# A change to a kernel

A Trainium2 kernel in Tile for eight cores. Each change is traced through the code before it is run; then its result is given, and at the end why.

## The inputs

From the reference program:

~~~python
kernel_name = 'mk_cond_seq_d2_seqx_r4_d7d582'
~~~

The reference program's inputs, by name, type and shape, before any split over the cores:

~~~text
x: bfloat16 [2, 1024, 256]
cond_1024: bfloat16 [2, 256]
L0_cond_W_mod: bfloat16 [256, 1536]
L0_cond_b_mod: bfloat16 [1536]
L0_cond_W_qkv: bfloat16 [256, 3072]
L0_cond_W_out: bfloat16 [1024, 256]
L0_cond_b_out: bfloat16 [256]
L0_cond_W1: bfloat16 [256, 1024]
L0_cond_b1: bfloat16 [1024]
L0_cond_W2: bfloat16 [1024, 256]
L0_cond_b2: bfloat16 [256]
L1_cond_norm_g: bfloat16 [256]
L1_cond_norm_b: bfloat16 [256]
L1_cond_Wq: bfloat16 [256, 256]
L1_cond_bq: bfloat16 [256]
L1_cond_Wk: bfloat16 [256, 256]
L1_cond_bk: bfloat16 [256]
L1_cond_Wv: bfloat16 [256, 256]
L1_cond_bv: bfloat16 [256]
L1_cond_emb_W: bfloat16 [256, 512]
L1_cond_emb_b: bfloat16 [512]
L1_cond_sn_g: bfloat16 [256]
L1_cond_sn_b: bfloat16 [256]
L1_cond_out_W: bfloat16 [256, 256]
L1_cond_out_b: bfloat16 [256]
~~~

## The kernel

This version passes the check below. Parts that the changes do not touch are left out, as marked.

~~~python
from contextlib import ExitStack
from concourse import bass, mybir
from concourse.libnrt import get_dma_mask_from_physical, logical_to_physical_core_id
from concourse.masks import make_identity
BF = mybir.dt.bfloat16
F32 = mybir.dt.float32
ALU = mybir.AluOpType
ACTF = mybir.ActivationFunctionType
AX = mybir.AxisListType
ET = mybir.EngineType
GROUP = [list(range(8))]
EPS = 1e-5
SET_LN_EXP, SET_GELU, SET_SILU = 6, 10, 18
# ... lines 14 to 16 left out
def kernel(tc, ins, outs):
    nc = tc.nc
    with ExitStack() as ctx:
        const = ctx.enter_context(tc.sbuf_pool(name="const", bufs=1))
        wk = ctx.enter_context(tc.sbuf_pool(name="wk", bufs=2))
        ctx.enter_context(tc.manual_schedule())
        P = lambda shape, dt, name: const.tile(shape, dt, name=name)
        dma = nc.sync.dma_start
        def load_table(i):
            nc.scalar.add_instruction(mybir.InstLoadActFuncSet(
                name=nc.get_next_instruction_name(), engine=ET.Activation, act_func_set_id=i))
# ... lines 28 to 31 left out
        ident = P([128, 128], BF, "ident")
        make_identity(nc, ident[:])
        bm = P([128, 8], F32, "bm")
        nc.gpsimd.memset(bm[:], 1.0)
        nc.gpsimd.affine_select(out=bm[:], in_=bm[:], compare_op=ALU.is_ge, fill=0.0, base=0,
                                pattern=[[-16, 8]], channel_multiplier=1)
        nc.gpsimd.affine_select(out=bm[:], in_=bm[:], compare_op=ALU.is_ge, fill=0.0, base=15,
# ... lines 39 to 42 left out
        zero = P([128, 512], BF, "zero")
        nc.vector.memset(zero[:], 0.0)
# ... lines 45 to 54 left out
        load_table(SET_LN_EXP)
# ... lines 56 to 59 left out
        for s in (1, 0, 2):
            dma(out=wqkv[:, s, :, :], in_=wqkv_v[:, :, bass.ds(gidx * 256 + s * 1024, 256)])
# ... lines 62 to 64 left out
        def load_bc(key, src):
            bcr[key] = P([128, 256], BF, "bc_" + key)
            dma(out=bcr[key][:], in_=src.to_broadcast([128, 256]))
# ... lines 68 to 73 left out
        dma(out=xown[:], in_=ins["x"][0, bass.ds(gidx * 256, 256), :].rearrange("(h p) f -> p h f", p=128))
# ... lines 75 to 78 left out
        for nm, n in (("L1_cond_emb_b", 512), ("L1_cond_norm_g", 256), ("L1_cond_norm_b", 256),
                      ("L1_cond_sn_g", 256), ("L1_cond_sn_b", 256), ("L0_cond_b1", 1024), ("L1_cond_bq", 256),
                      ("L1_cond_bv", 256)):
            rows[nm] = RB[:, off:off + n]
            dma(out=RB[0:1, off:off + n], in_=row(nm))
# ... lines 84 to 92 left out
        for nm in ("Wk", "Wv", "Wq", "out_W"):
            lw[nm] = P([128, 2, 256], BF, "l_" + nm)
            dma(out=lw[nm][:], in_=ins["L1_cond_" + nm][:, :].rearrange("(c p) n -> p c n", p=128))
        wall = P([128, 2, 3072], BF, "wall")
        dma(out=wall[:], in_=wqkv_v)
        ones128 = P([128, 128], BF, "ones128")
        nc.vector.memset(ones128[:], 1.0)
# ... lines 100 to 104 left out
        def f_par():
            nc.vector.tensor_reduce(out=par[:], in_=bm[:].rearrange("p (a i) -> p i a", i=2), axis=AX.X, op=ALU.add)
# ... lines 107 to 111 left out
        ga = [P([128, 8, 256], BF, f"ga{h}") for h in range(2)]
        b4_dve = (nc.vector.partition_id() // 4) * 4
        attn = ExitStack()
        ps = attn.enter_context(tc.psum_pool(name="ps", bufs=2))
        S_ = lambda shape=[128, 1024], dt=F32: ps.tile(shape, dt, name="s", tag="s", bufs=2)
        O_ = lambda: ps.tile([128, 2, 512], F32, name="o", tag="o", bufs=1)
        M_ = lambda shape=[128, 512], dt=F32: ps.tile(shape, dt, name="m", tag="m", bufs=2)
        mm = nc.tensor.matmul
        wu = S_()[:, 0:512]
        def warm(n):
            for _ in range(n):
                mm(wu, lhsT=zero[:, 0:128], rhs=zero[:], start=True, stop=True)
# ... lines 124 to 127 left out
        def colmm(out, r, off, first):
            mm(out, lhsT=r[:, off:off + 128], rhs=ones128[:, 0:1], start=first, stop=True, skip_group_check=True)
# ... lines 130 to 134 left out
        def stats(h, gs):
            st = wk.tile([128, 4, 6], F32, name="st")
# ... lines 137 to 140 left out
        def rstd(h):
            nc.scalar.activation(out=rs[:, h, :], in_=mv[:, h, :, 1], func=ACTF.Ln, bias=epsc[:])
            nc.scalar.activation(out=rs[:, h, :], in_=rs[:, h, :], func=ACTF.Exp, scale=-0.5)
        stats(0, [2, 3])
        stats(0, [0, 1])
        pct = O_()
# ... lines 147 to 149 left out
        se = wk.tile([128, 2], F32, name="se")
# ... lines 151 to 153 left out
        nc.vector.tensor_scalar(out=se[:], in0=pc, scalar1=-1.0, scalar2=80.0, op0=ALU.mult, op1=ALU.min)
        nc.scalar.activation(out=se[:], in_=se[:], func=ACTF.Exp)
        warm(4)
        def neg_mr(h):
            nc.vector.scalar_tensor_tensor(out=nmr[:, h, :], in0=mv[:, h, :, 0], scalar=-1.0, in1=rs[:, h, :],
                                           op0=ALU.mult, op1=ALU.mult)
        def norm_dve(h, g):
            nc.vector.tensor_scalar(out=xn[:, h, g, :], in0=xt[:, h, g, :], scalar1=mv[:, h, g, 0:1],
                                    scalar2=rs[:, h, g:g + 1], op0=ALU.subtract, op1=ALU.mult)
        def norm_act(h, g):
            nc.scalar.activation(out=xn[:, h, g, :], in_=xt[:, h, g, :], func=ACTF.Identity,
                                 scale=rs[:, h, g:g + 1], bias=nmr[:, h, g:g + 1])
# ... lines 166 to 169 left out
        nc.vector.tensor_scalar(out=se[:], in0=se[:], scalar1=1.0, scalar2=None, op0=ALU.add)
# ... lines 171 to 173 left out
        nc.vector.tensor_tensor(out=sc_own[:], in0=pc, in1=se[:], op=ALU.mult)
# ... lines 175 to 178 left out
        for j in range(4):
            for c in range(2):
                mm(pm[:, j:j + 1], lhsT=wmod1[:, c, j * 128:(j + 1) * 128], rhs=sc_own[:, c:c + 1],
# ... lines 182 to 184 left out
        nc.vector.tensor_scalar(out=modc[:, 2:4], in0=pm[:, 2:4], scalar1=1.0, scalar2=None, op0=ALU.add)
        def transp(h, c, t):
            for g in range(4):
                nc.tensor.transpose(t[:, g * 128:(g + 1) * 128], xn[:, h, g, c * 128:(c + 1) * 128], ident[:])
        def modulate(h, c, t, eng):
            o = xnT[:, c, h * 512:(h + 1) * 512]
            if eng == "d":
                nc.vector.tensor_scalar(out=o, in0=t[:, 0:512], scalar1=modc[:, 2 + c:3 + c], scalar2=modc[:, c:c + 1],
                                        op0=ALU.mult, op1=ALU.add)
            else:
                nc.scalar.activation(out=o, in_=t[:, 0:512], func=ACTF.Identity, scale=modc[:, 2 + c:3 + c],
                                     bias=modc[:, c:c + 1])
        tE = [M_([128, 512], BF), M_([128, 512], BF)]
# ... lines 198 to 200 left out
        def modpart(c, lo, hi, eng):
            o = xnT[:, c, lo:hi]
            if eng == "d":
                nc.vector.tensor_scalar(out=o, in0=tE[c][:, lo:hi], scalar1=modc[:, 2 + c:3 + c],
                                        scalar2=modc[:, c:c + 1], op0=ALU.mult, op1=ALU.add)
            else:
                nc.scalar.activation(out=o, in_=tE[c][:, lo:hi], func=ACTF.Identity, scale=modc[:, 2 + c:3 + c],
                                     bias=modc[:, c:c + 1])
# ... lines 209 to 211 left out
        ve = wk.tile([128, 4], F32, name="ve4")
        nc.vector.tensor_scalar(out=ve[:], in0=mv[:, 1, :, 1], scalar1=EPS, scalar2=None, op0=ALU.add)
        nc.gpsimd.tensor_tensor(out=rs[:, 1, :], in0=ve[:], in1=mhalf[:, 0:1].to_broadcast([128, 4]), op=ALU.pow)
# ... lines 215 to 219 left out
        def qk(p, s, h, eng="d", part=None):
            key = ("qk", p, s, h)
            if part != 1:
                steps[key] = M_()
            t = steps[key]
            for c in range(2) if part is None else (part,):
                mm(t[:], lhsT=wqkv[:, s, c, p * 128:(p + 1) * 128], rhs=xnT[:, c, h * 512:(h + 1) * 512],
# ... lines 227 to 230 left out
            if eng == "a":
# ... lines 232 to 234 left out
        def vtile(t2, part=None):
            if part != 1:
                steps[t2] = M_()
            t = steps[t2]
            for i in range(2) if part is None else (part,):
                for c in range(2):
                    mm(t[:, i * 256:(i + 1) * 256], lhsT=xnT[:, c, (t2 * 2 + i) * 128:(t2 * 2 + i + 1) * 128],
# ... lines 242 to 252 left out
        NU = len(units)
# ... lines 254 to 256 left out
        def emit_s(u):
            h, p, kt = units[u]
            s = S_()
            for e in range(2):
                r = slice(e * 64, (e + 1) * 64)
                mm(s[:, e * 512:(e + 1) * 512], lhsT=KT[p][r, kt * 128:(kt + 1) * 128],
                   rhs=QT[p][r, h * 512:(h + 1) * 512], start=True, stop=True)
            st_s[u] = s
        def emit_exp(u):
            pe = wk.tile([128, 1024], BF, name="pexp", bufs=5)
            nc.scalar.activation(out=pe[:], in_=st_s.pop(u)[:], func=ACTF.Exp, scale=0.125)
            st_p[u] = pe
        def emit_pv(u):
            h, p, kt = units[u]
            if kt == 0:
                acc[(h, p)] = O_()
            o = acc[(h, p)][:, :, 0:260].rearrange("q e (c d) -> q e c d", c=4)
            for e in range(2):
                for c in range(4):
                    mm(o[:, e, c, :], lhsT=st_p[u][:, e * 512 + c * 128:e * 512 + (c + 1) * 128],
                       rhs=V[:, kt, p * 2 + e, :], start=(kt == 0 and c == 0), stop=(kt == 7), skip_group_check=True)
        rall = P([128, 4, 2, 4], F32, "rall")
        def emit_norm(hp):
            o = acc.pop(hp)[:, :, 0:260].rearrange("q e (c d) -> q e c d", c=4)
            r = rall[:, hp[0] * 2 + hp[1], :, :]
            nc.vector.reciprocal(out=r, in_=o[:, :, :, 64])
            on = wk.tile([128, 4, 2, 64], BF, name="on")
            nc.vector.tensor_tensor(out=on[:].rearrange("q c e d -> q e c d"), in0=o[:, :, :, 0:64],
                                    in1=r.unsqueeze(3).to_broadcast([128, 2, 4, 64]), op=ALU.mult)
            return on
        def emit_send(hp, on, dve=()):
            t = M_([128, 4, 128], BF)
            for c in range(4):
                nc.tensor.transpose(t[:, c, :], on[:, c, :, :].rearrange("q e d -> q (e d)"), ident[:])
            for f in dve:
                f()
            ot = ots[hp[0] * 2 + hp[1]]
            nc.vector.tensor_copy(out=ot[:, bass.ds(b4_dve, 4), :], in_=t[:])
            d = P([128, 8, 128], BF, f"OTr{hp[0]}{hp[1]}")
            OTr[hp] = d
            with tc.collective(replica_groups=GROUP, shared_outs=[d[:]], sems=1) as cc:
                inc = cc.remote_dma_broadcast_einops(d[:], ot[:], remote_sem=cc.sems[0], rearrange="R p S f -> S p R f")
                cc.wait_inc(cc.sems[0], inc, acquire=[d[:]])
        def f_odd_tr():
            ts = [M_([128, 512], BF) for _ in range(2)]
# ... lines 302 to 305 left out
        cols = P([128, 24], F32, "cols")
        colA = P([128, 2], F32, "colA")
        colB = P([128, 2], F32, "colB")
        scm = P([128, 2], F32, "scm")
        colt = {}
        def f_cols0(t):
            for j in range(4):
                colmm(t[:, j:j + 1], bmod, 768 + j * 128, j == 0)
                for c in range(2):
                    mm(t[:, j:j + 1], lhsT=wmod2[:, c, 256 + j * 128:384 + j * 128], rhs=sc_own[:, c:c + 1],
                       start=False, stop=True, skip_group_check=True)
        def f_cols0_ev(t):
            nc.vector.tensor_copy(out=cols[:, 8:10], in_=t[:, 0:2])
            nc.vector.tensor_scalar(out=scm[:], in0=t[:, 2:4], scalar1=1.0, scalar2=None, op0=ALU.add)
        def f_cols1(t):
            first = True
            for i, nm in enumerate(("L1_cond_norm_g", "L1_cond_norm_b", "L1_cond_sn_g", "L1_cond_sn_b")):
                for c in range(2):
                    colmm(t[:, i * 2 + c:i * 2 + c + 1], rows[nm], c * 128, first)
                    first = False
            for j in range(4):
                colmm(t[:, 8 + j:9 + j], rows["L1_cond_emb_b"], j * 128, False)
                for c in range(2):
                    mm(t[:, 8 + j:9 + j], lhsT=embw[:, c, j * 128:j * 128 + 128], rhs=sc_own[:, c:c + 1],
                       start=False, stop=True, skip_group_check=True)
        def f_cols1_ev(t):
            nc.vector.tensor_copy(out=cols[:, 0:8], in_=t[:, 0:8])
            nc.vector.tensor_copy(out=cols[:, 12:16], in_=t[:, 8:12])
            s1p = wk.tile([128, 2], F32, name="s1p")
            nc.vector.tensor_scalar(out=s1p[:], in0=cols[:, 12:14], scalar1=1.0, scalar2=None, op0=ALU.add)
            nc.vector.tensor_tensor(out=colA[:], in0=s1p[:], in1=cols[:, 4:6], op=ALU.mult)
            nc.vector.tensor_tensor(out=colB[:], in0=s1p[:], in1=cols[:, 6:8], op=ALU.mult)
            nc.vector.tensor_tensor(out=colB[:], in0=colB[:], in1=cols[:, 14:16], op=ALU.add)
        brows = {k: v[:] for k, v in bcr.items()}
        gmr = P([128, 2, 256], BF, "gmrows")
        def f_scB():
            nc.vector.tensor_copy(out=scB[:], in_=sc_own[:].unsqueeze(2).to_broadcast([128, 2, 128]))
        def f_brow(i):
            off, k = ((0, "gmsa"), (768, "gmlp"))[i]
            t = M_([128, 256])
            for c in range(2):
                mm(t[:], lhsT=scB[:, c, :], rhs=wmod2[:, c, off:off + 256], start=(c == 0), stop=(c == 1))
            nc.vector.tensor_tensor(out=gmr[:, i, :], in0=t[:], in1=brows["b_" + k], op=ALU.add)
            brows[k] = gmr[:, i, :]
        def f_memga():
            for t in ga:
# ... lines 352 to 355 left out
        res0 = P([128, 2, 256], F32, "res0")
        gb2 = P([128, 256], F32, "gb2")
        gob = P([128, 256], F32, "gob")
        def f_fold_wout(q):
            sl = slice(q * 4, q * 4 + 4)
            nc.vector.tensor_tensor(out=woutb[:, sl, :], in0=wout[:, sl, :],
                                    in1=brows["gmsa"].unsqueeze(1).to_broadcast([128, 4, 256]), op=ALU.mult)
        def f_fold_w2(q):
            sl = slice(q * 4, q * 4 + 4)
            nc.vector.tensor_tensor(out=w2b[:, sl, :], in0=w2[:, sl, :],
                                    in1=brows["gmlp"].unsqueeze(1).to_broadcast([128, 4, 256]), op=ALU.mult)
        def f_resA():
            tmp = wk.tile([128, 256], F32, name="gbo")
            nc.gpsimd.tensor_tensor(out=tmp[:], in0=brows["gmsa"], in1=brows["b_out"], op=ALU.mult)
            nc.gpsimd.tensor_tensor(out=res0[:], in0=xown[:], in1=tmp[:].unsqueeze(1).to_broadcast([128, 2, 256]),
                                    op=ALU.add)
        def f_resB():
            nc.gpsimd.tensor_tensor(out=gb2[:], in0=brows["gmlp"], in1=brows["b2"], op=ALU.mult)
            nc.gpsimd.tensor_tensor(out=gob[:], in0=brows["gate"], in1=brows["out_b"], op=ALU.mult)
        def f_fold_ow():
            nc.gpsimd.tensor_tensor(out=owb[:], in0=lw["out_W"][:],
                                    in1=brows["gate"].unsqueeze(1).to_broadcast([128, 2, 256]), op=ALU.mult)
        x1 = P([128, 2, 256], F32, "x1")
        x2 = P([128, 2, 256], F32, "x2")
        res1 = P([128, 2, 256], F32, "res1")
        res2 = P([128, 2, 256], F32, "res2")
        hT = P([128, 2, 2, 128], BF, "hT")
        gT = P([128, 2, 8, 128], BF, "gT")
        lnv = {}
        def outproj(h, t, ps_=(0, 1)):
            for p in ps_:
# ... lines 387 to 402 stand in the diff
                nc.gpsimd.tensor_tensor(out=r[:], in0=ve[:], in1=mhalf[:, 0:n], op=ALU.pow)
        def ln_rstd(key):
            m, r = lnv[key]
            nc.scalar.activation(out=r[:], in_=m[:, :, 1], func=ACTF.Ln, bias=epsc[:])
            nc.scalar.activation(out=r[:], in_=r[:], func=ACTF.Exp, scale=-0.5)
        def ln_apply(key, src, i=0):
            m, r = lnv[key]
            o = wk.tile([128, 256], BF, name="lno", bufs=4)
            nc.vector.tensor_scalar(out=o[:], in0=src, scalar1=m[:, i, 0:1], scalar2=r[:, i:i + 1], op0=ALU.subtract,
                                    op1=ALU.mult)
            return o
        def transpose2(o, t):
            for c in range(2):
                nc.tensor.transpose(t[:, c, :], o[:, c * 128:(c + 1) * 128], ident[:])
        def evac2(dst, t, sc, sh):
            for c in range(2):
                nc.vector.tensor_scalar(out=dst[:, c, :], in0=t[:, c, :], scalar1=sc[:, c:c + 1],
                                        scalar2=sh[:, c:c + 1], op0=ALU.mult, op1=ALU.add)
        def ff1_bias(t, half):
            for i in range(4):
                k = half * 4 + i
                mm(t[:, i * 128:(i + 1) * 128], lhsT=rows["L0_cond_b1"][:, k * 128:(k + 1) * 128], rhs=ones128[:],
                   start=(i == 0), stop=False, skip_group_check=True)
        def ff1(t, half, h, cs=(0, 1)):
            for i in range(4):
                k = half * 4 + i
                for c in cs:
                    mm(t[:, i * 128:(i + 1) * 128], lhsT=w1[:, c, k * 128:(k + 1) * 128], rhs=hT[:, h, c, :],
                       start=False, stop=(c == 1), skip_group_check=True)
        fl = P([128, 1], F32, "fl")
        fg = P([128, 8, 1], F32, "fg")
        slowi = P([128, 1], mybir.dt.int32, "slowi")
        gt = {}
        def g_local():
            c = wk.tile([128, 32], F32, name="gc")
            ra = rall[:].rearrange("q i e c -> q (i e c)")
            nc.vector.tensor_scalar(out=c[:], in0=ra, scalar1=1.0 / SUM_HI, scalar2=1.0 / SUM_LO, op0=ALU.max, op1=ALU.min)
            nc.vector.tensor_tensor(out=c[:], in0=c[:], in1=ra, op=ALU.is_equal)
            nc.vector.tensor_reduce(out=fl[:], in_=c[:], axis=AX.X, op=ALU.add)
        def g_send():
# ... lines 443 to 452 stand in the diff
                                      max_val=1, skip_runtime_bounds_check_because="written as 0 or 1 by a comparison")
        t0 = {}
        def f_t0_op(p):
            if p == 0:
                t0["po"] = M_([128, 256])
            outproj(0, t0["po"], (p,))
            if p == 1:
                nc.vector.tensor_tensor(out=x1[:, 0, :], in0=t0["po"][:], in1=res0[:, 0, :], op=ALU.add)
                ln_stats("l2_0", [x1[:, 0, :]], "p")
        def f_t0_apply():
            t0["o"] = ln_apply("l2_0", x1[:, 0, :])
        fill = {u: [] for u in range(NU + 1)}
        post = {u: [] for u in range(NU + 1)}
        fill[0] = [f_odd_tr]
        fill[1] = [lambda: qk(0, 1, 1), lambda: vtile(1)]
        fill[3] = [lambda: vtile(2, 0)]
        fill[4] = [lambda: vtile(2, 1), lambda: qk(0, 0, 1, "d", 0)]
        fill[5] = [lambda: qk(0, 0, 1, "d", 1), lambda: vtile(3, 0)]
        fill[6] = [lambda: vtile(3, 1), f_par]
        fill[7] = [f_scB]
        fill[9] = [lambda: qk(1, 1, 0)]
        fill[11] = [lambda: qk(1, 0, 0, "d", 0)]
        fill[12] = [lambda: qk(1, 0, 0, "d", 1)]
        fill[13] = [lambda: qk(1, 1, 1, "d", 0), f_memga]
        fill[14] = [lambda: qk(1, 1, 1, "d", 1)]
        fill[17] = [lambda: qk(1, 0, 1)]
        fill[19] = [lambda: f_brow(0)]
        fill[20] = [f_resA, lambda: f_fold_wout(0)]
        fill[21] = [lambda: f_fold_wout(1)]
        fill[22] = [lambda: f_brow(1)]
# ... lines 483 to 489 stand in the diff
        for u in range(NU + 1):
            if u + 1 < NU:
                emit_s(u + 1)
            if u < NU:
                emit_exp(u)
            new = None
            pre = u == 1 or (u % 8 == 1 and u > 1)
            if pre:
                for f in fill[u]:
                    f()
            for v in pv_at.get(u, [u - 1] if u else []):
                h, p, kt = units[v]
                emit_pv(v)
                if kt == 7:
                    new = ((h, p), emit_norm((h, p)))
# ... lines 505 to 509 left out
            for f in fill[u] if not pre else ():
                f()
        load_table(SET_GELU)
        colt0 = S_()
        pf0 = S_()
        def warma(n, t):
            for _ in range(n):
                mm(t[:, 0:512], lhsT=zero[:, 0:128], rhs=zero[:], start=True, stop=True)
        f_cols0(colt0)
        warma(1, pf0)
        t0t = ps.tile([128, 2, 128], BF, name="o", tag="o", bufs=1)
        emit_send(*pend, dve=[f_t0_apply])
        f_cols0_ev(colt0)
        transpose2(t0["o"], t0t)
        for c in range(2):
            nc.scalar.activation(out=hT[:, 0, c, :], in_=t0t[:, c, :], func=ACTF.Identity, scale=scm[:, c:c + 1],
                                 bias=cols[:, 8 + c:9 + c])
        g_local()
        g_send()
        colt = M_()
        f_cols1(colt)
        f_cols1_ev(colt)
        for half in range(2):
            ff1_bias(pf0[:, half * 512:(half + 1) * 512], half)
        warma(2, colt0)
        for half in range(2):
            ff1(pf0[:, half * 512:(half + 1) * 512], half, 0)
# ... lines 537 to 546 stand in the diff
        xT2 = P([128, 2, 2, 128], BF, "xT2")
        ek = P([128, 2, 256], BF, "ek")
# ... lines 549 to 555 stand in the diff
            transpose2(o, t)
            return t
        def l3_ev(h, t):
            evac2(xT2[:, h, :, :], t, cols[:, 0:2], cols[:, 2:4])
        def k_mm(h):
            pk = T_([128, 2, 128])
            for o in range(2):
                for c in range(2):
                    mm(pk[:, o, :], lhsT=lw["Wk"][:, c, o * 128:(o + 1) * 128], rhs=xT2[:, h, c, :],
                       start=(c == 0), stop=(c == 1))
            return pk
        def k_max(h, pk):
            nm = wk.tile([128, 2], BF, name="nm")
            nc.vector.tensor_reduce(out=nm[:], in_=pk[:], axis=AX.X, op=ALU.max, negate=True)
            dg = wk.tile([128, 2, 128], BF, name="dg")
            nc.vector.tensor_tensor(out=dg[:], in0=ident[:].unsqueeze(1).to_broadcast([128, 2, 128]),
                                    in1=nm[:].unsqueeze(2).to_broadcast([128, 2, 128]), op=ALU.mult)
            nc.vector.tensor_copy(out=cx[:, h, :, 17], in_=nm[:])
            return dg
        def kv_mm(h):
            pkt, pvt = T_([128, 256]), T_([128, 256])
            for c in range(2):
                mm(pkt[:], lhsT=xT2[:, h, c, :], rhs=lw["Wk"][:, c, :], start=(c == 0), stop=False,
                   skip_group_check=True)
            for c in range(2):
                mm(pvt[:], lhsT=xT2[:, h, c, :], rhs=lw["Wv"][:, c, :], start=(c == 0), stop=(c == 1))
            return pkt, pvt
        def k_shift(pkt, dg):
            for o in range(2):
                mm(pkt[:, o * 128:(o + 1) * 128], lhsT=ones128[:], rhs=dg[:, o, :], start=False, stop=(o == 1),
                   skip_group_check=True)
        def v_copy(h, t):
            nc.vector.tensor_copy(out=vv[:, h, :, 0:32], in_=t[:].rearrange("p (a n) -> p a n", a=8))
        def ctx_mm(h):
            t = T_([128, 2, 33])
            for o in range(2):
                for j in range(4):
                    mm(t[j * 32:(j + 1) * 32, o, :], lhsT=ek[:, h, o * 128 + j * 32:o * 128 + (j + 1) * 32],
                       rhs=vv[:, h, o * 4 + j, :], start=(o == 0), stop=True, skip_group_check=True)
            return t
        def ctx_pack(h, t):
            tmp = wk.tile([128, 2, 16], F32, name="cxm")
            nc.vector.tensor_scalar(out=tmp[:], in0=t[:, :, 16:32], scalar1=par[:, 1:2], scalar2=None, op0=ALU.mult)
            nc.vector.tensor_copy(out=cx[:, h, :, 16:17], in_=t[:, :, 32:33])
# ... lines 600 to 609 stand in the diff
            for c in range(2):
                mm(t[:], lhsT=xT2[:, h, c, :], rhs=lw["Wq"][:, c, :], start=False, stop=(c == 1))
            return t
        bc16 = lambda t: t[:].unsqueeze(2).to_broadcast([128, 16, 16])
        def q_sub(t):
            qm = wk.tile([128, 16], F32, name="qm")
            qs = wk.tile([128, 256], F32, name="qs")
            v3 = t[:].rearrange("p (h d) -> p h d", h=16)
            nc.vector.tensor_reduce(out=qm[:], in_=v3, axis=AX.X, op=ALU.max)
            nc.vector.tensor_tensor(out=qs[:].rearrange("p (h d) -> p h d", h=16), in0=v3, in1=bc16(qm), op=ALU.subtract)
            return qs
        def q_fin(h, qs):
            qd = wk.tile([128, 16], F32, name="qd")
            s3 = qs[:].rearrange("p (h d) -> p h d", h=16)
            nc.vector.tensor_reduce(out=qd[:], in_=s3, axis=AX.X, op=ALU.add)
            nc.vector.reciprocal(out=qd[:], in_=qd[:])
            nc.vector.tensor_tensor(out=qn[:, h, :].rearrange("p (h d) -> p h d", h=16), in0=s3, in1=bc16(qd), op=ALU.mult)
        def q_tr(h):
            t = T_([128, 2, 128], BF)
            transpose2(qn[:, h, :], t)
            nc.vector.tensor_copy(out=qT[:, h, :, :], in_=t[:])
        def safe_attention():
# ... lines 632 to 638 stand in the diff
                           rhs=xnT[:, c, bass.ds(gidx_pe * 128 + h * 512, 128)], start=(c == 0), stop=(c == 1))
                q2 = wk.tile([128, 2, 128], BF, name="q2", bufs=1)
                nc.vector.tensor_copy(out=q2[:], in_=tq[:])
# ... lines 642 to 658 stand in the diff
                    on2 = wk.tile([128, 128], BF, name="on2", bufs=1)
# ... lines 660 to 694 stand in the diff
                nc.vector.tensor_tensor(out=one(x1), in0=po[:], in1=one(res0), op=ALU.add)
# ... lines 696 to 745 stand in the diff
        for half in range(2):
            nc.scalar.activation(out=gT[:, 1, half * 4:half * 4 + 4, :].rearrange("p a b -> p (a b)"), in_=pf[half],
                                 func=ACTF.Gelu)
        l3_tr(0, t30)
        l3_ev(0, t30)
        attn.close()
# ... lines 752 to 760 stand in the diff
        py1 = T_([128, 256])
        ff2(1, py1, range(0, 4))
        pkt0, pvt0 = kv_mm(0)
        ff2(1, py1, range(4, 8))
        k_shift(pkt0, dg0)
        v_copy(0, pvt0)
        nc.scalar.activation(out=ek[:, 0, :], in_=pkt0[:], func=ACTF.Exp)
        pq0 = q_mm(0)
        nc.vector.tensor_tensor(out=x2[:, 1, :], in0=py1[:], in1=res1[:, 1, :], op=ALU.add)
        ln_stats("l3_1", [x2[:, 1, :]])
        ln_rstd("l3_1")
        nc.gpsimd.tensor_tensor(out=res2[:, 1, :], in0=x2[:, 1, :], in1=gob[:], op=ALU.add)
        qs0 = q_sub(pq0)
        cp0 = ctx_mm(0)
        warm2(4)
        t31 = l3_tr(1)
        ctx_pack(0, cp0)
        ctx_send(0)
        nc.scalar.activation(out=qs0[:], in_=qs0[:], func=ACTF.Exp)
        l3_ev(1, t31)
        warm2(1)
        pk1 = k_mm(1)
        dg1 = k_max(1, pk1)
        pkt1, pvt1 = kv_mm(1)
        k_shift(pkt1, dg1)
        nc.scalar.activation(out=ek[:, 1, :], in_=pkt1[:], func=ACTF.Exp)
        v_copy(1, pvt1)
        pq1 = q_mm(1)
        cp1 = ctx_mm(1)
        ctx_pack(1, cp1)
        ctx_send(1)
        qs1 = q_sub(pq1)
        nc.scalar.activation(out=qs1[:], in_=qs1[:], func=ACTF.Exp)
        q_fin(0, qs0)
        q_fin(1, qs1)
        q_tr(0)
        q_tr(1)
# ... lines 798 to 821 stand in the diff
        nc.vector.reciprocal(out=rc[:], in_=cs[:, :, 16])
        BD = P([128, 2, 8, 16], BF, "BD")
        for o in range(2):
            nc.vector.scalar_tensor_tensor(out=BD[:, o, :, :], in0=cs[:, o, 0:16].unsqueeze(1).to_broadcast([128, 8, 16]),
                                           scalar=rc[:, o:o + 1], in1=bm[:].unsqueeze(2).to_broadcast([128, 8, 16]),
                                           op0=ALU.mult, op1=ALU.mult)
        for h in range(2):
# ... lines 829 to 846 stand in the diff
        for h in range(2):
            for c in range(2):
                mm(pz[h][:], lhsT=sT[:, c, h, :], rhs=owb[:, c, :], start=(c == 0), stop=(c == 1))
            nc.vector.tensor_tensor(out=og[:, h, :], in0=pz[h][:], in1=res2[:, h, :], op=ALU.add)
        with tc.collective(replica_groups=GROUP, shared_outs=[ga[0][:], ga[1][:]], sems=2) as cc:
            for arm in tc.SwitchCoreId([ET.Pool], n=128):
                me = arm.logical % 8
                base = arm.logical - me
                dst = logical_to_physical_core_id(base)
                src = logical_to_physical_core_id(arm.logical)
                mask = get_dma_mask_from_physical(src, dst)
                for h in range(2):
                    cc.remote_dma(ga[h][:, me, :], og[:, h, :], remote_sem=cc.sems[h], pid=dst % 8,
                                  routing_id=arm.pa.rid, dma_engine_mask=mask)
                if me == 0:
                    n = sum(bin(get_dma_mask_from_physical(logical_to_physical_core_id(base + r), dst)).count("1")
                            for r in range(8))
# ... lines 864 to 867 stand in the diff
~~~

## The check

Each version is built for the chip and then run in the instruction-level simulator with its race detector on. The run must end, and the outputs must be finite and agree with the reference within bounds. A version can fail by a data race, a semaphore race, a deadlock, NaN or inf, wrong values, a read of memory that it has not written, or a refusal by the build. The simulator fills memory that was never written with NaN and refuses most reads of bytes that still belong to an earlier tile. Tile gives a tile its slot at its first write; tiles of one tag take their slots in the order in which the code first writes them, while other ready work may be reordered; a deadlock over slots is found when the kernel is built.

## Change 1, to the kernel above

~~~diff
--- before.py
+++ after.py
@@ -387,16 +387,17 @@
                 for g in range(4):
                     mm(t[:, 0:256], lhsT=OTr[(h, p)][:, bass.ds(b4_pe + g, 1), :].rearrange("p a j -> p (a j)"),
                        rhs=woutb[:, g * 2 + p, :], start=(p == 0 and g == 0), stop=(p == 1 and g == 3))
-        def ln_stats(key, srcs, eng="a"):
+        def ln_stats(key, srcs, eng="a", mid=lambda: None):
             n = len(srcs)
             st = wk.tile([128, n, 6], F32, name="lst", bufs=4)
-            m = wk.tile([128, n, 2], F32, name="lmv", bufs=4)
-            r = wk.tile([128, n], F32, name="lrs", bufs=4)
+            if key not in lnv:
+                lnv[key] = P([128, n, 2], F32, "lmv" + key), P([128, n], F32, "lrs" + key)
+            m, r = lnv[key]
             for i, src in enumerate(srcs):
                 nc.vector.bn_stats(out=st[:, i, :], in_=src)
+            mid()
             for i in range(n):
                 nc.vector.bn_aggr(out=m[:, i, :], in_=st[:, i, :])
-            lnv[key] = (m, r)
             if eng == "p":
                 ve = wk.tile([128, n], F32, name="lve", bufs=4)
                 nc.vector.tensor_scalar(out=ve[:], in0=m[:, :, 1], scalar1=EPS, scalar2=None, op0=ALU.add)
@@ -443,10 +444,12 @@
             with tc.collective(replica_groups=GROUP, shared_outs=[fg[:]], sems=1) as cc:
                 inc = cc.remote_dma_broadcast_einops(fg[:], fl[:], remote_sem=cc.sems[0], repeat="R p f -> S p R f")
                 cc.wait_inc(cc.sems[0], inc, acquire=[fg[:]])
+        gct = P([128, 1], BF, "gct")
+        def g_red():
+            nc.vector.tensor_reduce(out=gct[:], in_=fg[:, :, 0], axis=AX.X, op=ALU.min)
         def g_flag(t):
-            c = wk.tile([128, 1], BF, name="gct")
-            nc.vector.tensor_reduce(out=c[:], in_=fg[:, :, 0], axis=AX.X, op=ALU.min)
-            mm(t, lhsT=ones128[:], rhs=c[:], start=True, stop=True)
+            mm(t, lhsT=ones128[:], rhs=gct[:], start=True, stop=True)
+        def g_int(t):
             nc.vector.tensor_scalar(out=slowi[:], in0=t, scalar1=32.0 * 128 - 0.5, scalar2=None, op0=ALU.is_lt)
         def g_load():
             gt["rv"] = nc.values_load(slowi[0:1, 0:1], engines=(ET.PE, ET.Activation, ET.DVE, ET.Pool, ET.SP), min_val=0,
@@ -483,7 +486,7 @@
         fill[23] = [lambda: f_fold_w2(0), f_resB]
         fill[26] = [lambda: f_fold_w2(1)]
         fill[27] = [lambda: f_t0_op(0)]
-        fill[30] = [lambda: f_t0_op(1)]
+        fill[29] = [lambda: f_t0_op(1)]
         pv_at = {1: [], 2: [0], 3: [1, 2], 9: [], 10: [8, 9], 17: [], 18: [16, 17], 25: [], 26: [24, 25]}
         emit_s(0)
         pend = None
@@ -537,10 +540,6 @@
         nc.scalar.activation(out=gT[:, 0, :, :].rearrange("p a b -> p (a b)"), in_=pf0[:], func=ACTF.Gelu)
         nc.gpsimd.tensor_tensor(out=res1[:, 0, :], in0=x1[:, 0, :], in1=gb2[:], op=ALU.add)
         f_fold_ow()
-        wt = S_()
-        def warm2(n):
-            for _ in range(n):
-                mm(wt[:, 0:512], lhsT=zero[:, 0:128], rhs=zero[:], start=True, stop=True)
         def ff2(h, t, ks=range(8)):
             for k in ks:
                 mm(t[:], lhsT=gT[:, h, k, :], rhs=w2b[:, k, :], start=(k == 0), stop=(k == 7))
@@ -549,7 +548,7 @@
         qn = P([128, 2, 256], BF, "qn")
         qT = P([128, 2, 2, 128], BF, "qT")
         cx = P([128, 2, 2, 18], F32, "cx")
-        gx = P([128, 2, 8, 36], F32, "gx")
+        gx = P([128, 8, 2, 36], F32, "gx")
         def l3_tr(h, t=None):
             o = ln_apply(f"l3_{h}", x2[:, h, :])
             t = t or T_([128, 2, 128], BF)
@@ -600,10 +599,10 @@
             nc.vector.scalar_tensor_tensor(out=cx[:, h, :, 0:16], in0=t[:, :, 0:16], scalar=par[:, 0:1], in1=tmp[:],
                                            op0=ALU.mult, op1=ALU.add)
         def ctx_send(h):
-            with tc.collective(replica_groups=GROUP, shared_outs=[gx[:, h, :, :]], sems=1) as cc:
-                inc = cc.remote_dma_broadcast_einops(gx[:, h, :, :], cx[:, h, :, :].rearrange("p o n -> p (o n)"),
+            with tc.collective(replica_groups=GROUP, shared_outs=[gx[:, :, h, :]], sems=1) as cc:
+                inc = cc.remote_dma_broadcast_einops(gx[:, :, h, :], cx[:, h, :, :].rearrange("p o n -> p (o n)"),
                                                      remote_sem=cc.sems[0], repeat="R p f -> S p R f")
-                cc.wait_inc(cc.sems[0], inc, acquire=[gx[:, h, :, :]])
+                cc.wait_inc(cc.sems[0], inc, acquire=[gx[:, :, h, :]])
         def q_mm(h):
             t = T_([128, 256])
             mm(t[:], lhsT=ones128[:], rhs=rows["L1_cond_bq"], start=True, stop=False)
@@ -632,7 +631,7 @@
             load_table(SET_LN_EXP)
             res = P([128, 2, 8, 128], BF, "slow")
             with tc.For_i(0, 8, 1) as hp:
-                tq = T_([128, 2, 128])
+                tq = M_([128, 2, 128])
                 for h in range(2):
                     for c in range(2):
                         mm(tq[:, h, :], lhsT=wall[:, c, bass.ds(hp * 128, 128)],
@@ -642,17 +641,17 @@
                 k2 = wk.tile([128, 1024], BF, name="k2", bufs=1)
                 v2 = wk.tile([128, 8, 128], BF, name="v2", bufs=1)
                 for n in range(2):
-                    tk = T_()
+                    tk = S_()[:, 0:512]
                     for c in range(2):
-                        mm(tk[:], lhsT=wall[:, c, bass.ds(hp * 128 + 1024, 128)],
+                        mm(tk, lhsT=wall[:, c, bass.ds(hp * 128 + 1024, 128)],
                            rhs=xnT[:, c, n * 512:(n + 1) * 512], start=(c == 0), stop=(c == 1))
-                    nc.vector.tensor_copy(out=k2[:, n * 512:(n + 1) * 512], in_=tk[:])
-                    tv = T_([128, 4, 128])
+                    nc.vector.tensor_copy(out=k2[:, n * 512:(n + 1) * 512], in_=tk)
+                    tv = S_()[:, 0:512].rearrange("q (a b) -> q a b", a=4)
                     for i in range(4):
                         for c in range(2):
                             mm(tv[:, i, :], lhsT=xnT[:, c, (n * 4 + i) * 128:(n * 4 + i + 1) * 128],
                                rhs=wall[:, c, bass.ds(hp * 128 + 2048, 128)], start=(c == 0), stop=(c == 1))
-                    nc.vector.tensor_copy(out=v2[:, n * 4:n * 4 + 4, :], in_=tv[:])
+                    nc.vector.tensor_copy(out=v2[:, n * 4:n * 4 + 4, :], in_=tv)
                 with tc.For_i(0, 2, 1) as h:
                     q3 = wk.tile([128, 128], BF, name="q3", bufs=1)
                     nc.vector.tensor_copy(out=q3[:], in_=q2[:, bass.ds(h, 1), :].rearrange("q a b -> q (a b)"))
@@ -660,35 +659,36 @@
                     for e in range(2):
                         r = slice(e * 64, (e + 1) * 64)
                         nm = wk.tile([128, 6], F32, name="snm")
-                        s2 = [T_() for _ in range(2)]
+                        s_ = S_()
+                        s2 = [s_[:, n * 512:(n + 1) * 512] for n in range(2)]
                         for n in range(2):
-                            mm(s2[n][:], lhsT=q3[r, :],
+                            mm(s2[n], lhsT=q3[r, :],
                                rhs=k2[r, n * 512:(n + 1) * 512], start=True, stop=True)
-                            nc.vector.tensor_reduce(out=nm[:, n:n + 1], in_=s2[n][:], axis=AX.X, op=ALU.max)
+                            nc.vector.tensor_reduce(out=nm[:, n:n + 1], in_=s2[n], axis=AX.X, op=ALU.max)
                         nc.vector.tensor_scalar(out=nm[:, 2:3], in0=nm[:, 0:1], scalar1=nm[:, 1:2], scalar2=-0.125,
                                                 op0=ALU.max, op1=ALU.mult)
                         pr = wk.tile([128, 1024], BF, name="pexp", bufs=5)
                         for n in range(2):
-                            nc.scalar.activation(out=pr[:, n * 512:(n + 1) * 512], in_=s2[n][:], func=ACTF.Exp, scale=0.125,
+                            nc.scalar.activation(out=pr[:, n * 512:(n + 1) * 512], in_=s2[n], func=ACTF.Exp, scale=0.125,
                                                  bias=nm[:, 2:3], accum_out=nm[:, 3 + n:4 + n])
-                        tt = T_([128, 8, 128], BF)
+                        tt = M_([128, 8, 128], BF)
                         for n in range(8):
                             nc.tensor.transpose(tt[:, n, :], pr[:, n * 128:(n + 1) * 128], ident[:])
                         pT = wk.tile([128, 8, 128], BF, name="pT2", bufs=1)
                         nc.vector.tensor_copy(out=pT[:], in_=tt[:])
-                        to = T_([128, 64])
+                        to = M_([128, 64])
                         for n in range(8):
                             mm(to[:], lhsT=pT[:, n, :], rhs=v2[:, n, r], start=(n == 0), stop=(n == 7))
                         nc.vector.tensor_tensor(out=nm[:, 5:6], in0=nm[:, 3:4], in1=nm[:, 4:5], op=ALU.add)
                         nc.vector.reciprocal(out=nm[:, 5:6], in_=nm[:, 5:6])
                         nc.vector.tensor_scalar(out=on2[:, r], in0=to[:], scalar1=nm[:, 5:6], scalar2=None, op0=ALU.mult)
-                    to = T_([128, 128], BF)
+                    to = M_([128, 128], BF)
                     nc.tensor.transpose(to[:], on2[:], ident[:])
                     nc.vector.tensor_copy(out=res[:, bass.ds(h, 1), bass.ds(hp, 1), :].rearrange("q a b c -> q (a b c)"),
                                           in_=to[:])
             with tc.For_i(0, 2, 1) as h:
                 one = lambda t: t[:, bass.ds(h, 1), :].rearrange("q a b -> q (a b)")
-                po = T_([128, 256])
+                po = M_([128, 256])
                 for k in range(8):
                     mm(po[:], lhsT=res[:, bass.ds(h, 1), k, :].rearrange("q a b -> q (a b)"), rhs=woutb[:, k, :],
                        start=(k == 0), stop=(k == 7))
@@ -696,50 +696,50 @@
                 nc.gpsimd.tensor_tensor(out=one(res1), in0=one(x1), in1=gb2[:], op=ALU.add)
                 ln_stats("s2", [one(x1)], "p")
                 o = ln_apply("s2", one(x1))
-                t = T_([128, 2, 128], BF)
+                t = M_([128, 2, 128], BF)
                 transpose2(o, t)
                 for c in range(2):
                     nc.vector.tensor_scalar(out=hT[:, bass.ds(h, 1), c, :].rearrange("q a b -> q (a b)"), in0=t[:, c, :],
                                             scalar1=scm[:, c:c + 1], scalar2=cols[:, 8 + c:9 + c], op0=ALU.mult, op1=ALU.add)
             load_table(SET_GELU)
             with tc.For_i(0, 8, 1) as k:
-                t = T_([128, 2, 128])
+                t = M_([128, 2, 128])
                 mm(t[:], lhsT=rows["L0_cond_b1"][:, bass.ds(k * 128, 128)], rhs=ones128[:].unsqueeze(1).to_broadcast([128, 2, 128]),
                    start=True, stop=False)
                 for c in range(2):
                     mm(t[:], lhsT=w1[:, c, bass.ds(k * 128, 128)], rhs=hT[:, :, c, :], start=False, stop=(c == 1))
                 nc.scalar.activation(out=gT[:, :, bass.ds(k, 1), :].rearrange("q h a b -> q h (a b)"), in_=t[:], func=ACTF.Gelu)
-            t = T_([128, 256])
+            t = M_([128, 256])
             ff2(0, t)
             nc.vector.tensor_tensor(out=x2[:, 0, :], in0=t[:], in1=res1[:, 0, :], op=ALU.add)
-            nc.gpsimd.tensor_tensor(out=res2[:, 0, :], in0=x2[:, 0, :], in1=gob[:], op=ALU.add)
-            ln_stats("s3_0", [x2[:, 0, :]], "p")
-            o = ln_apply("s3_0", x2[:, 0, :])
-            t = T_([128, 2, 128], BF)
-            transpose2(o, t)
-            l3_ev(0, t)
-        po1 = ps.tile([128, 256], F32, name="o", tag="o", bufs=1)
-        py0, t21 = M_([128, 256]), M_([128, 2, 128], BF)
-        t30, tfl = M_([128, 2, 128], BF), M_([128, 1])
-        pfs = S_()
-        pf = [pfs[:, half * 512:(half + 1) * 512] for half in range(2)]
+            ln_stats("l2_1", [x1[:, 1, :]], "p")
+        po1 = S_()[:, 0:256]
+        pfo = O_()
+        pf = [pfo[:, half, :] for half in range(2)]
         outproj(1, po1, (0,))
+        for _ in range(4):
+            mm(pf[0], lhsT=zero[:, 0:128], rhs=zero[:], start=True, stop=True)
+        outproj(1, po1, (1,))
+        py0, tfl = M_([128, 256]), M_([128, 1])
+        ff2(0, py0)
         for half in range(2):
             ff1_bias(pf[half], half)
-        warm2(4)
-        outproj(1, po1, (1,))
-        ff2(0, py0)
-        nc.vector.tensor_tensor(out=x1[:, 1, :], in0=po1[:], in1=res0[:, 1, :], op=ALU.add)
-        ln_stats("l2_1", [x1[:, 1, :]], "p")
+        nc.vector.tensor_tensor(out=x1[:, 1, :], in0=po1, in1=res0[:, 1, :], op=ALU.add)
+        ln_stats("l2_1", [x1[:, 1, :]], "p", mid=g_red)
+        g_flag(tfl[:])
         nc.vector.tensor_tensor(out=x2[:, 0, :], in0=py0[:], in1=res1[:, 0, :], op=ALU.add)
+        g_int(tfl[:])
+        g_load()
+        with tc.If(gt["rv"] > 0, preferred_fallthrough_block=False):
+            safe_attention()
+        t21, t30 = M_([128, 2, 128], BF), M_([128, 2, 128], BF)
         o = ln_apply("l2_1", x1[:, 1, :])
-        ln_stats("l3_0", [x2[:, 0, :]], "p")
+        transpose2(o, t21)
+        def ev_h1():
+            evac2(hT[:, 1, :, :], t21, scm, cols[:, 8:10])
+        ln_stats("l3_0", [x2[:, 0, :]], "p", mid=ev_h1)
         nc.gpsimd.tensor_tensor(out=res1[:, 1, :], in0=x1[:, 1, :], in1=gb2[:], op=ALU.add)
         nc.gpsimd.tensor_tensor(out=res2[:, 0, :], in0=x2[:, 0, :], in1=gob[:], op=ALU.add)
-        warm2(2)
-        transpose2(o, t21)
-        evac2(hT[:, 1, :, :], t21, scm, cols[:, 8:10])
-        g_flag(tfl[:])
         for c in range(2):
             for half in range(2):
                 ff1(pf[half], half, 1, (c,))
@@ -752,9 +752,9 @@
         tp = ctx.enter_context(tc.psum_pool(name="tp", bufs=1, reuse_waits="tile"))
         T_ = lambda shape=[128, 512], dt=F32: tp.tile(shape, dt, name="t", tag="t", bufs=7)
         wt = tp.tile([128, 512], F32, name="wt", tag="wt", bufs=1)
-        g_load()
-        with tc.If(gt["rv"] > 0, preferred_fallthrough_block=False):
-            safe_attention()
+        def warm2(n):
+            for _ in range(n):
+                mm(wt[:], lhsT=zero[:, 0:128], rhs=zero[:], start=True, stop=True)
         load_table(SET_LN_EXP)
         pk0 = k_mm(0)
         dg0 = k_max(0, pk0)
@@ -798,24 +798,17 @@
         pyy = [T_([128, 256]) for _ in range(2)]
         for h in range(2):
             mm(pyy[h][:], lhsT=ones128[:], rhs=rows["L1_cond_bv"], start=True, stop=False, skip_group_check=True)
-        gxv = gx[:].rearrange("p t r (o n) -> p t r o n", o=2)
-        b4 = bass.ds(b4_dve, 4)
+        g8 = gx[:, bass.ds(b4_dve, 4), :, :].rearrange("p r t (o n) -> p (r t) o n", o=2)
         gm = wk.tile([128, 2], F32, name="gm")
-        gm2 = wk.tile([128, 2, 2], F32, name="gm2")
-        for h in range(2):
-            nc.vector.tensor_reduce(out=gm2[:, h, :], in_=gxv[:, h, b4, :, 17].rearrange("p r o -> p o r"), axis=AX.X,
-                                    op=ALU.min)
-        nc.vector.tensor_tensor(out=gm[:], in0=gm2[:, 0, :], in1=gm2[:, 1, :], op=ALU.min)
-        wr = wk.tile([128, 2, 4, 2], F32, name="wr")
-        for h in range(2):
-            nc.vector.tensor_tensor(out=wr[:, h, :, :], in0=gm[:].unsqueeze(1).to_broadcast([128, 4, 2]),
-                                    in1=gxv[:, h, b4, :, 17], op=ALU.subtract)
+        nc.vector.tensor_reduce(out=gm[:], in_=g8[:, :, :, 17].rearrange("p r o -> p o r"), axis=AX.X, op=ALU.min)
+        wr = wk.tile([128, 8, 2], F32, name="wr")
+        nc.vector.tensor_tensor(out=wr[:], in0=gm[:].unsqueeze(1).to_broadcast([128, 8, 2]), in1=g8[:, :, :, 17],
+                                op=ALU.subtract)
         nc.scalar.activation(out=wr[:], in_=wr[:], func=ACTF.Exp)
+        load_table(SET_SILU)
         wx = wk.tile([128, 2, 17, 8], F32, name="wx")
-        for h in range(2):
-            nc.vector.tensor_tensor(out=wx[:, :, :, h * 4:(h + 1) * 4].rearrange("p o n r -> p r o n"),
-                                    in0=gxv[:, h, b4, :, 0:17],
-                                    in1=wr[:, h, :, :].unsqueeze(3).to_broadcast([128, 4, 2, 17]), op=ALU.mult)
+        nc.vector.tensor_tensor(out=wx[:].rearrange("p o n r -> p r o n"), in0=g8[:, :, :, 0:17],
+                                in1=wr[:].unsqueeze(3).to_broadcast([128, 8, 2, 17]), op=ALU.mult)
         cs = wk.tile([128, 2, 17], F32, name="cs")
         nc.vector.tensor_reduce(out=cs[:], in_=wx[:], axis=AX.X, op=ALU.add)
         rc = wk.tile([128, 2], F32, name="rc")
@@ -829,18 +822,17 @@
             for o in range(2):
                 mm(pyy[h][:, o * 128:(o + 1) * 128], lhsT=qT[:, h, o, :], rhs=BD[:, o, :, :].rearrange("p h l -> p (h l)"),
                    start=False, stop=(o == 1), skip_group_check=True)
-        tY = T_([128, 2, 2, 128], BF)
-        ln_stats("l4", [pyy[0][:], pyy[1][:]])
-        ln_rstd("l4")
-        load_table(SET_SILU)
+        tY = [T_([128, 2, 128], BF) for _ in range(2)]
+        ln_stats("l4", [pyy[0][:], pyy[1][:]], "p")
         for h in range(2):
             o = ln_apply("l4", pyy[h][:], h)
             for c in range(2):
-                nc.tensor.transpose(tY[:, c, h, :], o[:, c * 128:(c + 1) * 128], ident[:])
+                nc.tensor.transpose(tY[h][:, c, :], o[:, c * 128:(c + 1) * 128], ident[:])
         sT = P([128, 2, 2, 128], BF, "sT")
-        for c in range(2):
-            nc.scalar.activation(out=sT[:, c, :, :], in_=tY[:, c, :, :], func=ACTF.Silu, scale=colA[:, c:c + 1],
-                                 bias=colB[:, c:c + 1])
+        for h in range(2):
+            for c in range(2):
+                nc.scalar.activation(out=sT[:, c, h, :], in_=tY[h][:, c, :], func=ACTF.Silu, scale=colA[:, c:c + 1],
+                                     bias=colB[:, c:c + 1])
         og = P([128, 2, 256], BF, "og")
         outv = outs[0][:, :, :].rearrange("b (g h p) f -> h p (b g) f", p=128, h=2)
         pz = [T_([128, 256]) for _ in range(2)]
@@ -864,4 +856,4 @@
                     for h in range(2):
                         cc.wait_inc(cc.sems[h], n, acquire=[ga[h][:]])
         for h in range(2):
-            (nc.sync if h else nc.scalar).dma_start(out=outv[h], in_=ga[h][:])
+            (nc.scalar if h else nc.sync).dma_start(out=outv[h], in_=ga[h][:])
~~~

### Trace

1. Hunks in order.
- `ln_stats`: `m`, `r` become const tiles per key, and a `mid()` hook sits between bn_stats and bn_aggr.
- `g_flag` splits into `g_red`, `g_flag`, `g_int`, with `gct` a const bf16 [128,1].
- `f_t0_op(1)` moves from fill 30 to 29.
- The early `wt = S_()` and `warm2` go; `warm2` is defined later over tp's `wt`.
- `gx` becomes [128,8,2,36]; `ctx_send` writes `gx[:, :, h, :]`.
- `safe_attention` takes `M_`/`S_` instead of `T_`, and ends with `ln_stats("l2_1", ...)`.
- Tail of attention: `po1` in tag s, `pf` in tag o, the flag and the If moved before t21/t30.
- The state merge uses `g8`; SILU loads earlier; l4 rstd goes to Pool; `tY` splits in two; the output queues swap.

2. `ln_stats` state. Could a key be read before it is written, or lost across the If? `lnv[key]` is filled at the first call. "l2_1" is called before the If, which creates the tiles; the call inside `safe_attention` finds the key and rewrites the same bytes; `ln_apply("l2_1", ...)` after the If reads them. On the skipped branch the first values stand, on the taken branch the second. "s2" tiles are created inside a For_i body, traced once, and `ln_apply("s2", ...)` in that same body reads them. "l3_0", "l3_1", "l2_0" and "l4" are each called once. Names such as "lmvl2_1" are distinct. All closed by `if key not in lnv`.

3. Flag chain. `g_red` reads `fg`, whose arrival is acquired in `g_send` by `cc.wait_inc(cc.sems[0], inc, acquire=[fg[:]])`, traced earlier. It runs as `mid` of l2_1, then `g_flag(tfl[:])` multiplies ones128 by `gct`: 128 times the minimum, against 32*128 - 0.5, so a full count of 32 gives 4096 and flag 0. `g_int` writes `slowi`, then `g_load` reads it on five engines, then `gt["rv"]` feeds the If. Each writer precedes its reader. The second call of l2_1 inside the If has the default `mid`, so nothing is repeated.

4. fill 29. Does `OTr[(0, 1)]` exist by then? The qk calls give p=1, h=0 at 9 to 12, for units 16 to 23, and p=1, h=1 at 17, so (0,1) ends at v=23, emitted at u=24 by the default `[u - 1]`. The lines that call `emit_send` in the loop (505 to 509) are left out. Four units lie between 24 and 29, and the final send after the loop is `emit_send(*pend, ...)`, so a block's send follows its norm by a little. Unit 29 looks late enough, though the unseen lines keep a small doubt. `t0["po"]` holds one m slot for units 27 to 29, shorter than before.

5. PSUM slots before the If. Tags: s is 2 slots of 2 banks, o 1 of 2 banks, m 2 of 1 bank: 8 banks. `colt0` and `pf0` hold s. `colt0` is last written by `warma(2, colt0)` and last read by `f_cols0_ev`; `pf0` is read by the Gelu. `po1 = S_()[:, 0:256]` takes the older slot once those are over. `pfo = O_()` follows `t0t`, last read by the two Identity activations. `py0` and `tfl` take the m slots after `colt` and the send's `t`, whose readers are all issued earlier. No first write waits for an instruction that stands behind it.

6. The warm matmuls into `pf[0]`. Do they spoil the accumulation? `ff1_bias` for i=0 has `start=(i == 0)`, which clears the bank's bits, and i=1..3 overwrite clear bits, as the Trainium skill's PSUM page describes for a first matmul followed by matmuls without the flag. `po1` lies in a tag-s bank, so the four warm matmuls between `outproj(1, po1, (0,))` and `(1,)` do not clear its bits. `pf[1]` is handled alike. `pf` stays live across the If in tag o, and `safe_attention` uses only tags m and s.

7. Slots inside the If. On entry py0 was read by the x2 add, tfl by `g_int`, po1 by the x1 add, so both m and both s slots can be freed. Outer trip 0: `tq` (1 KiB) in m, copied to q2; n=0: `tk` in s, copied, `tv` in s, copied; n=1 the same. Inner h=0, e=0: `s_` of 4 KiB in s, s2[0] and s2[1] one bank each; `tt` is 8*128*2 = 2048 bytes, one bank; `to` after it. e=1 repeats; the last `to` is bf16. A middle and the last trip are alike. At most two m tiles are wanted at once, and each is consumed before the third. `tk` and `s2[n]` are already APs, and their uses drop `[:]`; `tv[:, i, :]` matches its rearranged 4 by 128 shape.

8. Slow-path values. After the If, x2[:,0] comes from inside, since `t = M_([128, 256])`, `ff2(0, t)` and the add rewrite it; l3_0 statistics, res2[:,0], res1[:,1], hT[:,1] and gT[:,1] are formed afterwards from the rewritten x1 and x2. The removed lines for res2, s3_0 and `l3_ev` are thus redone by common code. Tables: `safe_attention` ends on SET_GELU, and the later Gelu finds it.

9. After the If. `t21, t30` get m slots; `transpose2(o, t21)` precedes `ev_h1`, which evacuates to hT[:,1] before ff1 reads it. t30 is read by `l3_ev(0, t30)` ahead of `attn.close()`. Every printed `warm2` call follows its new definition, and `T_` no longer appears in `safe_attention`.

10. `gx`. Row stride 72, h stride 36: `"p r t (o n) -> p (r t) o n"` merges to step 36, count 8. h=0 and h=1 sends write disjoint 144-byte runs, each acquired by its own view. `gm` is [128,2], `wr` [128,8,2], `wx` viewed p r o n is [128,8,2,17], equal to `g8[:, :, :, 0:17]`. Three free dims, as before. The core-range base now steps 72 elements through `bass.ds(b4_dve, 4)`. Both halves of four cores are covered.

11. l4 on Pool. `ve` is [128,2], and the unchanged line reads `mhalf[:, 0:n]`, now with n=2; every earlier "p" call printed has n=1. Is mhalf two wide? Its allocation is left out. The other use, `mhalf[:, 0:1].to_broadcast([128, 4])`, slices a column explicitly where the [128,1]-style `epsc[:]` does not, which suggests more than one column; it cannot be settled. All operands are SBUF, as Pool needs. `ve` is written by DVE from `m`, so no PSUM operand reaches Pool.

12. Tables and `tY`. After `load_table(SET_SILU)` the only ACT compute is Silu, since `ln_rstd("l4")` is gone. `tY[h]` has 2 of 7 slots, with pyy and pz six in all. `sT[:, c, h, :]` is filled for all four pairs before pz reads it. The output swap still follows the acquire of both ga tiles.

13. Weighing. No certain fault emerged. The riskiest new access is the PSUM used inside the moved If beside a live `pf`; it is closed by `pfo = O_()`, a tag that `safe_attention` never uses. The remaining doubts are the unseen width of `mhalf` and the unseen send lines; either would show as a refusal by the build. The forecast is a pass.

Verdict before the run: it passes the check (chance of passing: 80 in 100).

### Result

The version passed the check.

## Why change 1 passed

A near version read memory that it had not written, or went out of bounds:

~~~text
concourse.bass_interp.WorkerFailure: Worker process crashed during simulation: 1 (exit code 1), 2 (exit code 1), 3 (exit code 1), 4 (exit code 1), 5 (exit code 1), 6 (exit code 1), 7 (exit code 1), 8 (exit code 1)
Worker 1 raised RuntimeError: Attempt to read data for sbuf tensor gct_333 (id: 85) accessed memory that's uninitialized
(The other workers' errors are in this exception's `raised`, and on stderr.)
~~~

From that version to this one:

~~~diff
--- before.py
+++ after.py
@@ -725,7 +725,7 @@
         for half in range(2):
             ff1_bias(pf[half], half)
-        g_flag(tfl[:])
         nc.vector.tensor_tensor(out=x1[:, 1, :], in0=po1, in1=res0[:, 1, :], op=ALU.add)
         ln_stats("l2_1", [x1[:, 1, :]], "p", mid=g_red)
+        g_flag(tfl[:])
         nc.vector.tensor_tensor(out=x2[:, 0, :], in0=py0[:], in1=res1[:, 0, :], op=ALU.add)
         g_int(tfl[:])
~~~

The place where the near version broke is the split of the old `g_flag` into `g_red`, `g_flag` and `g_int`. `gct` is now written only by `g_red`, and `g_red` runs only as the `mid` hook of `ln_stats("l2_1", [x1[:, 1, :]], "p", mid=g_red)`. The matmul `mm(t, lhsT=ones128[:], rhs=gct[:], start=True, stop=True)` has its data only if it is written after that call.

This version has `g_flag(tfl[:])` directly after the `ln_stats` line and before `g_int(tfl[:])`, so the chain runs `fg`, `gct`, `tfl`, `slowi`, `g_load`.

The near version had `g_flag(tfl[:])` before the `x1` add, hence before the only writer of `gct`. Its message names that tile: "sbuf tensor gct_333 (id: 85) accessed memory that's uninitialized". By itself Tile draws a read's dependency on a write only to a write already traced; a later one gives the earlier read nothing to wait for. The rule comes from the code's order and the message together.

On a chip. No chip run of this version is shown, and a pass in the simulator leaves that open.

The trace in hindsight. The forecast was right. Step 3 decided it: it follows `g_red` as `mid`, then `g_flag`, `g_int`, `g_load`, and its 4096 against 32*128 - 0.5 recounts correctly. Its "128 times the minimum" is false in general: the matmul sums the 128 partitions' minima, which equals that only when all partitions agree, as they do at the full count.

Step 4 leaves out the p=1, h=1 call at fills 13 and 14, and its "ends at v=23, emitted at u=24" is only partly shown. `pv_at` gives `25: []` and nothing for 24, so v=23 does fall at u=24; but the step ties units 16 to 23 to (0,1) by fill positions, while the `units` list is left out. That tie is an inference, not a shown fact; nothing printed makes it false.

Step 11 left the width of `mhalf` open; the pass settles it, as it settles step 4's doubt about the send. The slow path of steps 7 and 8 is not shown by the result to have been run.

To carry over. When a helper is split and its first half is passed as a callback, find the call that runs the callback and check that it stands before the first read of the tile that the callback alone writes.
